# A change to a kernel

A Trainium2 kernel in Tile for eight cores. Each change is traced through the code before it is run; then its result is given, and at the end why.

## The inputs

From the reference program:

~~~python
kernel_name = 'mk_seq_postln_d1_jaxref_r8_14185c'
_drawn_inputs = setup_float32
def setup_float32(seed: int=0):
    np.random.seed(seed)
    _w = jnp.asarray
    def _L0_attn_setup():
        import jax, jax.numpy as jnp
        import numpy as np
        HIDDEN = 256
        NUM_HEADS = 16
        HEAD_SIZE = HIDDEN // NUM_HEADS
        SEQ = 256
        BATCH = 2
        def alibi_causal_bias(seq_len: int, num_heads: int) -> jnp.ndarray:
            i = jnp.arange(seq_len)[:, None]
            j = jnp.arange(seq_len)[None, :]
            dist = -(i - j).astype(jnp.float32)
            causal = jnp.where(j > i, -jnp.inf, 0.0)
            base = jnp.where(j > i, 0.0, dist) + causal
            if num_heads <= 8:
                slopes = jnp.asarray([1.0 / 2 ** k for k in range(num_heads)], jnp.float32)
            else:
                slopes = jnp.asarray([1.0 / 2 ** (k / 2) for k in range(num_heads)], jnp.float32)
            return slopes[None, :, None, None] * dist[None, None] * (j <= i)[None, None] + causal[None, None]
        key = jax.random.key(0)
        ks = jax.random.split(key, 3)
        sd = 1.0 / np.sqrt(HIDDEN)
        return {'x': jax.random.normal(ks[0], (BATCH, SEQ, HIDDEN), jnp.float32), 'Wqkv': jax.random.normal(ks[1], (HIDDEN, 3 * HIDDEN), jnp.float32) * sd, 'bqkv': jnp.zeros((3 * HIDDEN,), jnp.float32), 'Wo': jax.random.normal(ks[2], (HIDDEN, HIDDEN), jnp.float32) * sd, 'bo': jnp.zeros((HIDDEN,), jnp.float32)}
    _L0_attn_in = _L0_attn_setup()
    def _L0_ffn_setup():
        import jax, jax.numpy as jnp
        import numpy as np
        D_MODEL = 256
        D_EXPERT = 1024
        EPS = 1e-08
        def ternary_quant(w):
            scale = jnp.mean(jnp.abs(w)) + EPS
            q = jnp.clip(jnp.round(w / scale), -1.0, 1.0) * scale
            return w + jax.lax.stop_gradient(q - w)
        key = jax.random.key(0)
        k_x, k_up, k_gate, k_down = jax.random.split(key, 4)
        std_in = 1.0 / np.sqrt(D_MODEL)
        std_exp = 1.0 / np.sqrt(D_EXPERT)
        return {'x': jax.random.normal(k_x, (4, 256, D_MODEL), dtype=jnp.float32), 'W_up': jax.random.normal(k_up, (D_EXPERT, D_MODEL), dtype=jnp.float32) * std_in, 'W_gate': jax.random.normal(k_gate, (D_EXPERT, D_MODEL), dtype=jnp.float32) * std_in, 'W_down': jax.random.normal(k_down, (D_MODEL, D_EXPERT), dtype=jnp.float32) * std_exp}
    _L0_ffn_in = _L0_ffn_setup()
    _d = {'L0_attn_x': _L0_attn_in['x'], 'L0_attn_Wqkv': _L0_attn_in['Wqkv'], 'L0_attn_bqkv': _L0_attn_in['bqkv'], 'L0_attn_Wo': _L0_attn_in['Wo'], 'L0_attn_bo': _L0_attn_in['bo'], 'L0_ffn_W_up': _L0_ffn_in['W_up'], 'L0_ffn_W_gate': _L0_ffn_in['W_gate'], 'L0_ffn_W_down': _L0_ffn_in['W_down']}
    _x0 = _d['L0_attn_x']
    _d['L0_attn_x'] = jax.random.normal(jax.random.fold_in(jax.random.key(0), 1), (8, 512, 256), dtype=_x0.dtype)
    del _x0
    return _d
def setup_float32(seed=0):
    import zlib
    import numpy as np
    out = dict(_drawn_inputs(seed))
    spreads = {'L0_attn_bqkv': (0.0, 0.1), 'L0_attn_bo': (0.0, 0.1)}
    factors = {}
    for name, (base, spread) in spreads.items():
        noise = np.random.default_rng([zlib.crc32(name.encode()), seed]).standard_normal(out[name].shape)
        drawn = base * np.exp(spread * noise) if base else spread * noise
        out[name] = jnp.asarray(drawn.astype(out[name].dtype))
    for name, factor in factors.items():
        out[name] = (out[name] * factor).astype(out[name].dtype)
    return out
def setup_inputs():
    return {k: jnp.asarray(v).astype(jnp.bfloat16) for k, v in setup_float32(0).items()}
~~~

## The kernel

This version passes the check below. Lines that stand in the diff are not repeated here, as marked.

~~~python
import ml_dtypes
import numpy as np
import concourse.bass as bass
from concourse import mybir
BF = mybir.dt.bfloat16
F32 = mybir.dt.float32
I32 = mybir.dt.int32
ACT = mybir.ActivationFunctionType
ALU = mybir.AluOpType
AX = mybir.AxisListType
# ... lines 11 to 17 stand in the diff
        "L0_attn_x": (ALL8, None, None),
        "L0_ffn_W_up": (ALL8, None),
        "L0_ffn_W_gate": (ALL8, None),
        "L0_ffn_W_down": (None, ALL8),
    }
def _bf16_parts(v, n):
    parts, rest = [], np.float64(np.float32(v))
    for _ in range(n):
        p = np.float64(np.float32(rest).astype(ml_dtypes.bfloat16))
        parts.append(p)
        rest = rest - p
# ... lines 29 to 55 stand in the diff
        self.deps, self.alloc, self.frees = [d for d in deps if d], alloc, frees
        self.bank = self.start = self.end = None
def plan(ops, banks, hop=0.2, near=0.12, slack=0.05):
    free_at = {}
    pools = {c: {b: 0.0 for b in bs} for c, bs in banks.items()}
    left, order = list(ops), []
    while left:
        best = {}
        for op in left:
            if any(d.end is None for d in op.deps):
                continue
            eng0 = free_at.get(op.eng, 0.0)
            est = max([eng0] + [d.end + (near if d.eng == op.eng else hop) * (d.eng != "pe" or op.eng != "pe") for d in op.deps])
            if op.alloc:
                if not pools[op.alloc]:
                    continue
                est = max(est, min(pools[op.alloc].values()))
            best.setdefault(op.eng, []).append((est, op.prio, op))
        picks = []
        for cands in best.values():
            first = min(c[0] for c in cands)
            picks.append(min((c for c in cands if c[0] <= first + slack), key=lambda c: c[1]))
        est, _, op = min(picks, key=lambda c: (c[0], c[1]))
        if op.alloc:
            pool = pools[op.alloc]
            op.bank = min(pool, key=lambda k: pool[k])
            del pool[op.bank]
        op.start, op.end = est, est + op.cost
        free_at[op.eng] = op.end
        for a in op.frees:
            pools[a.alloc][a.bank] = op.end + hop
        left.remove(op)
        order.append(op)
    return order
def kernel(tc, ins, outs):
    nc = tc.nc
    x, wqkv, bqkv = ins["L0_attn_x"], ins["L0_attn_Wqkv"], ins["L0_attn_bqkv"]
# ... lines 93 to 105 stand in the diff
        const = ctx.enter_context(tc.tile_pool(name="const", bufs=1))
        work = ctx.enter_context(tc.tile_pool(name="work", bufs=2))
        ps = ctx.enter_context(tc.tile_pool(name="ps", bufs=1, space=bass.MemoryType.PSUM))
        flip = [0]
        def nexty():
            flip[0] ^= 1
            return "b5" if flip[0] else "b6"
        x_sb = const.tile([128, NT, D], BF, name="x_sb")
        tab = const.tile([128, 256], BF, name="tab")
        idn, tri = tab[:, 0:128], tab[:, 128:256]
        w_sb = const.tile([128, 2, 768], BF, name="w_sb")
# ... lines 117 to 129 stand in the diff
        v_sb = const.tile([128, NT, NH, 17], BF, name="v_sb")
        xT = const.tile([128, 2, 512], BF, name="xT")
        E = mybir.EngineType
        pre = ctx.enter_context(ExitStack())
        pre.enter_context(tc.manual_schedule(engines={E.PE, E.DVE, E.Activation, E.Pool, E.SP}))
        wq = wqkv[:, :].rearrange("(k p) c -> p k c", p=128)
        nc.sync.dma_start(out=x_sb[:], in_=x[0].rearrange("(t p) d -> p t d", p=128))
        nc.scalar.dma_start(out=w_sb[:, :, 0:512], in_=wq[:, :, 0:512])
# ... lines 138 to 166 stand in the diff
        nc.sync.dma_start(out=wo_sb[:], in_=wo[:, :].rearrange("(k p) c -> p k c", p=128))
        wps = ps.tile([128, 512], F32, name="wps", tag="b7")
        for _ in range(5):
            nc.tensor.matmul(wps[:], lhsT=warm[:, 0:128], rhs=warm[:], start=True, stop=True)
        for half in range(2):
            tp = ps.tile([128, 2, 256], BF, name="tp", tag=nexty())
            for kt in range(2):
                for t in range(2):
                    nc.tensor.transpose(tp[:, kt, t * 128:(t + 1) * 128], x_sb[:, 2 * half + t, kt * 128:(kt + 1) * 128], idn)
# ... lines 176 to 183 stand in the diff
        part = const.tile([128, 3], F32, name="part")
        junk = const.tile([128, 256], BF, name="junk")
        every = const.tile([1, 8, 3], F32, name="every")
        psum_s = const.tile([1, 3], F32, name="psum_s")
        tot = const.tile([128, 3], F32, name="tot")
        scl = const.tile([128, 3], F32, name="scl")
        thr = const.tile([128, 6], F32, name="thr")
        cy = const.tile([128, 2], F32, name="cy")
# ... lines 192 to 201 stand in the diff
        def weight_sums():
            for m in range(3):
                nc.scalar.activation(junk[:], wn[m], ACT.Abs, accum_out=part[:, m:m + 1])
        def weight_totals():
            p3 = ps.tile([1, 3], F32, name="p3", tag=nexty())
            nc.tensor.matmul(p3[:], lhsT=ones_col[:], rhs=part[:], start=True, stop=True)
            nc.vector.tensor_copy(psum_s[:], p3[:])
            with tc.collective(replica_groups=GROUP, shared_outs=[every[:]], sems=1) as cc:
                inc = gather(cc, 0, every[:], psum_s[:])
                spread(1, nc.gpsimd, (2, 3))
                cc.wait_inc(cc.sems[0], inc, acquire=[every[:]])
        def weight_scales():
            p24 = ps.tile([128, 24], F32, name="p24", tag=nexty())
            nc.tensor.matmul(p24[:], lhsT=ones_row[:], rhs=every[:].rearrange("p r f -> p (r f)"), start=True, stop=True)
            nc.vector.tensor_reduce(tot[:], p24[:].rearrange("p (r f) -> p f r", f=3), AX.X, ALU.add)
        def weight_thresholds():
            n = 1.0 / (1024 * 256)
            nc.vector.tensor_scalar(thr[:, 3:6], tot[:], -0.5 * n, -0.5e-8, ALU.mult, ALU.add)
            nc.vector.tensor_scalar(thr[:, 0:3], tot[:], 0.5 * n, 0.5e-8, ALU.mult, ALU.add)
            nc.vector.tensor_scalar(scl[:], tot[:], n, 1e-8, ALU.mult, ALU.add)
        def weight_quant(m):
            nc.vector.tensor_scalar(tern[:, 0, m, :], wn[m], thr[:, m:m + 1], None, ALU.is_gt)
            nc.vector.tensor_scalar(tern[:, 1, m, :], wn[m], thr[:, 3 + m:4 + m], -1.0, ALU.is_lt, ALU.mult)
        def weight_turn(o, m):
            o.tile = ps.tile([128, 256], F32, name="wt", tag="b%d" % o.bank)
# ... lines 227 to 274 stand in the diff
        flag = const.tile([1, 1], I32, name="flag")
        nc.vector.tensor_scalar(flag[:], bnd[:], 4.0 * 72.0, None, ALU.is_gt)
        weight_scales()
# ... lines 278 to 311 stand in the diff
        order = [0, 1, 2, 3]
        x1 = const.tile([128, NT, D], BF, name="x1")
        ob = const.tile([128, NT, D], BF, name="ob")
        incs, ops = {}, []
        def op(*args, **kw):
            ops.append(Op(*args, **kw))
            return ops[-1]
        def bank(o, shape, dtype, name):
            o.tile = ps.tile(shape, dtype, name=name, tag="b%d" % o.bank)
            return o.tile
        def keep_warm(o, n):
            wps = bank(o, [128, 512], F32, "wps")
            for _ in range(n):
                nc.tensor.matmul(wps[:], lhsT=warm[:, 0:128], rhs=warm[:], start=True, stop=True)
        def turned(src, name, prio, dep):
            res = work.tile([128, 2, 128], BF, name=name)
            def turn(o=None):
                pt = bank(tr, [128, 2, 128], BF, "tp2")
                for k in range(2):
                    nc.tensor.transpose(pt[:, k, :], src[:, k * 128:(k + 1) * 128], idn)
            tr = op("pe", 0.14, prio, turn, [dep], alloc="P")
            cp = op("dve", 0.2, prio, lambda: nc.vector.tensor_copy(res[:], tr.tile[:]), [tr], frees=[tr])
            return res, cp
        def norm(y_op, y_ready, res, dst, prio, last):
            st = work.tile([128, 6], F32, name="st")
            mv = work.tile([128, 2], F32, name="mv")
            ve = work.tile([128, 1], F32, name="ve")
            rs = work.tile([128, 1], F32, name="rs")
            if last:
                ready, src, fr = y_ready, (lambda: y_op.tile[:]), [y_op]
            else:
                s = work.tile([128, D], F32, name="s_res")
                ready = op("dve", 0.335, prio, lambda: nc.vector.tensor_tensor(s[:], y_op.tile[:], res, ALU.add), [y_ready], frees=[y_op])
                src, fr = (lambda: s[:]), []
            a = op("dve", 0.335, prio + 0.01, lambda: nc.vector.bn_stats(st[:], src()), [ready])
            a = op("dve", 0.08, prio + 0.02, lambda: nc.vector.bn_aggr(mv[:], st[:]), [a])
            a = op("dve", 0.07, prio + 0.03, lambda: nc.vector.tensor_scalar(ve[:], mv[:, 1:2], 1e-5, None, ALU.add), [a])
            a = op("pool", 0.51, prio + 0.04, lambda: nc.gpsimd.tensor_tensor(rs[:], ve[:], mhalf[:], ALU.pow), [a])
            return op("dve", 0.45 if last else 0.32, prio + 0.05,
                      lambda: nc.vector.tensor_scalar(dst, src(), mv[:, 0:1], rs[:], ALU.subtract, ALU.mult), [a], frees=fr)
        def post(it, o_sb, ready, prio):
            last = it == order[-1]
            y = None
            if last:
# ... lines 356 to 362 stand in the diff
                if not last:
                    bank(y, [128, D], F32, "y")
                for k in range(2):
                    nc.tensor.matmul(y.tile[:], lhsT=oT[:, k, :], rhs=wo_sb[:, k, :], start=k == 0 and not last, stop=k == 1)
            pr = op("pe", 0.27, prio(1), project, [c, y], alloc=None if last else "P")
            y = y or pr
            n1 = norm(y, pr, None if last else xb_t[it], x1[:, it, :], prio(1), last)
            if not last:
                ops[-6].deps.append(xb_op[it])
            else:
                kw = op("pe", 1.6, prio(1) + 0.9, lambda: keep_warm(kw, 6), [pr], alloc="S")
                op("pe", 0.0, prio(1) + 0.91, lambda: None, [kw], frees=[kw])
            xT1, c = turned(x1[:, it, :], "x1T", prio(2), n1)
            hs, ups = [], []
            for half in range(2):
                def up(o, half, which):
                    bank(o, [128, 512], F32, "ug"[which])
                    for e in range(4):
                        for k in range(2):
                            a = (2 * which + k) * 128
                            nc.tensor.matmul(o.tile[:, e * 128:(e + 1) * 128], lhsT=wall[:, half * 4 + e, a:a + 128], rhs=xT1[:, k, :], start=k == 0, stop=k == 1)
                q = prio(3 + (0.01 if last else 1) * half)
                u = op("pe", 0.54, q, None, [c, wall_op], alloc="P")
                g = op("pe", 0.54, q + 0.1, None, [c, wall_op, u], alloc="P")
                u.fn = lambda u=u, half=half: up(u, half, 0)
                g.fn = lambda g=g, half=half: up(g, half, 1)
                ups += [u, g]
                th = work.tile([128, 512], BF, name="th", bufs=4)
                h = work.tile([128, 512], BF, name="h", bufs=4)
                ta = op("act", 0.57, q, lambda th=th, u=u: nc.scalar.activation(th[:], u.tile[:], ACT.Tanh, scale=thr[:, 0:1]), [u])
                if last:
                    gs = work.tile([128, 512], BF, name="gs")
                    hu = work.tile([128, 512], BF, name="hub")
                    ga = op("act", 0.57, q + 0.2, lambda gs=gs, g=g: nc.scalar.activation(gs[:], g.tile[:], ACT.Copy, scale=cy[:, 1:2]), [g], frees=[g])
                    a = op("dve", 0.6, q, lambda hu=hu, th=th, u=u: nc.vector.scalar_tensor_tensor(hu[:], th[:], 1.0, u.tile[:], ALU.add, ALU.mult), [ta], frees=[u])
                    a = op("dve", 0.35, q, lambda h=h, hu=hu, gs=gs: nc.vector.tensor_tensor(h[:], hu[:], gs[:], ALU.mult), [a, ga])
                else:
                    hu = work.tile([128, 512], F32, name="hu", bufs=3)
                    a = op("dve", 0.6, q, lambda hu=hu, th=th, u=u: nc.vector.scalar_tensor_tensor(hu[:], th[:], 1.0, u.tile[:], ALU.add, ALU.mult), [ta], frees=[u])
                    a = op("dve", 0.66, q, lambda h=h, hu=hu, g=g: nc.vector.scalar_tensor_tensor(h[:], hu[:], cy[:, 1:2], g.tile[:], ALU.mult, ALU.mult), [a, g], frees=[g])
                hs.append((h, a))
            def down(half):
                if half == 0:
                    bank(y2, [128, D], F32, "y")
                    if last:
                        nc.tensor.matmul(y2.tile[:], lhsT=idn, rhs=x1[:, it, :], start=True, stop=False)
                for e in range(4):
                    nc.tensor.matmul(y2.tile[:], lhsT=hs[half][0][:, e * 128:(e + 1) * 128], rhs=wall[:, half * 4 + e, 512:768],
                                     start=half == 0 and e == 0 and not last, stop=half == 1 and e == 3)
            y2 = op("pe", 0.54, prio(5), lambda: down(0), [hs[0][1]] + ups, alloc="P")
            d1 = op("pe", 0.54, prio(6), lambda: down(1), [hs[1][1], y2])
            n2 = norm(y2, d1, None if last else x1[:, it, :], ob[:, it, :], prio(6), last)
            def send():
                if last:
                    for n in range(2):
                        incs[it, n] = gather(cc, (it, 5)[n], recv[it][64 * n:64 * n + 64], ob[64 * n:64 * n + 64, it, :])
                else:
                    incs[it] = gather(cc, it, recv[it][:], ob[:, it, :])
            op("pool", 0.1, prio(6) + 0.1, send, [n2])
        steps = [(it, t, jt) for it in order for t in range(4) for jt in range(it + 1)]
        xb_t = {it: xb[:, it, :] for it in order}
        sp = {0: None, 1: None}
        for t in (2, 3):
            sp[t] = op("dve", 1.06, -20 + t, lambda t=t: spread(t, nc.vector))
        def scales():
            nc.vector.tensor_tensor(cy[:, 0:1], thr[:, 0:1], scl[:, 1:2], ALU.mult)
            nc.vector.tensor_tensor(cy[:, 1:2], cy[:, 0:1], scl[:, 2:3], ALU.mult)
        lim = op("dve", 0.25, -18.9, weight_thresholds)
        cps = []
        for m in range(3):
            q = op("dve", 0.4, -17.5 + 0.1 * m, lambda m=m: weight_quant(m), [lim])
            tw = op("pe", 0.28, -30 + 0.1 * m, None, [q], alloc="P")
            tw.fn = lambda tw=tw, m=m: weight_turn(tw, m)
            cps.append(op("act", 0.27, -30 + 0.1 * m, lambda tw=tw, m=m: nc.scalar.copy(mine[:, m * 256:(m + 1) * 256], tw.tile[:]), [tw], frees=[tw]))
        op("dve", 0.3, -10, scales, [lim])
        wsend = op("pool", 0.1, -10, lambda: incs.__setitem__("w", gather(cc, 4, wall[:], mine[:])), cps)
        nop = op("wire", 5.8, 0, lambda: None, [wsend])
        wall_op = op("pool", 0.1, 0, lambda: cc.wait_inc(cc.sems[4], incs["w"], acquire=[wall[:]]), [nop])
        xb_op = {}
        for n, it in enumerate(order[:-1]):
            xb_op[it] = op("pool", 0.65, 4 * n + 3,
# ... lines 444 to 454 stand in the diff
            for r in range(4):
                nc.tensor.matmul(o.tile[:, 4 * t + r, :], lhsT=p[:, r * 128:(r + 1) * 128], rhs=v_sb[:, jt, 4 * t + r, :],
# ... lines 457 to 467 stand in the diff
                e = op("pool", 0.58, b, select, [e])
            first = t == 0 and jt == 0
            c = op("pe", 0.11, b, None, [e, None if first else prev], alloc="O" if first else None)
            if first:
                o = c
            c.fn = lambda o=o, p=p, k=(it, t, jt): context(o, p, *k)
            prev = c
            if t == 3 and jt == it:
                rec = work.tile([128, NH, 1], F32, name="rec")
                o_sb = work.tile([128, NH, HD], BF, name="o_sb")
                def normalise(o=o, rec=rec, o_sb=o_sb):
                    nc.vector.reciprocal(rec[:], o.tile[:, :, 16:17])
                    nc.vector.tensor_tensor(o_sb[:], o.tile[:, :, 0:16], rec[:].to_broadcast([128, NH, HD]), ALU.mult)
                nn = op("dve", 0.62, -70, normalise, [c], frees=[o])
                post(it, o_sb, nn, (lambda k: k - 60) if it == order[-1] else (lambda k, b=b: b + GAMMA * (k + 1)))
        seq = plan(ops, {"S": [0, 1, 2], "O": [7], "P": [3, 4, 5, 6]})
        main = ctx.enter_context(ExitStack())
        main.enter_context(tc.manual_schedule(engines={E.PE, E.DVE, E.Activation, E.Pool}))
        if True:
            for o in seq:
                o.fn()
            for it in order[:-1]:
                cc.wait_inc(cc.sems[it], incs[it], acquire=[recv[it][:]])
            it = order[-1]
            for n in range(2):
                cc.wait_inc(cc.sems[(it, 5)[n]], incs[it, n], acquire=[recv[it][64 * n:64 * n + 64]])
        main.close()
        late.close()
        for n, it in enumerate(order[:-1]):
            eng = nc.sync if n % 2 == 0 else nc.scalar
            eng.dma_start(out=out[:, it * 128:(it + 1) * 128, :].rearrange("r p f -> p r f"), in_=recv[it][:])
        it = order[-1]
        for n in range(2):
            a = it * 128 + 64 * n
            (nc.sync, nc.scalar)[n].dma_start(out=out[:, a:a + 64, :].rearrange("r p f -> p r f"), in_=recv[it][64 * n:64 * n + 64])
~~~

## The check

Each version is built for the chip and then run in the instruction-level simulator with its race detector on. The run must end, and the outputs must be finite and agree with the reference within bounds. A version can fail by a data race, a semaphore race, a deadlock, NaN or inf, wrong values, a read of memory that it has not written, or a refusal by the build. The simulator fills memory that was never written with NaN and refuses most reads of bytes that still belong to an earlier tile. Tile gives a tile its slot at its first write; tiles of one tag take their slots in the order in which the code first writes them, while other ready work may be reordered; a deadlock over slots is found when the kernel is built.

## Change 1, to the kernel above

~~~diff
--- before.py
+++ after.py
@@ -11,7 +11,8 @@
 ALL8 = ("core_a", "core_b", "hbm")
 GROUP = [list(range(8))]
 NH, HD, NT, D = 16, 16, 4, 256
-NMOV, MAXROW = 11, 22
+AUG, GUARD, KROWS = 96, 64, 109
+GROUPS = ((0, 4), (4, 10), (10, 16))
 GAMMA = 4
 def input_shard_spec():
     return {
@@ -29,27 +30,31 @@
     return parts
 def _aug_tables():
     pos = np.arange(512)
-    mov = np.zeros((NMOV, 512), np.float32)
-    mov[0:2] = 1.0
-    mov[2] = pos - 256
+    sub = pos % 128 // 16
+    qa = np.zeros((13, NH, 4, 128), np.float32)
+    ka = np.zeros((13, 3, 512), np.float32)
+    qg = np.zeros((28, 4, 4, 128), np.float32)
+    kg = np.zeros((28, 512), np.float32)
+    ka[0:3] = pos - 256
+    ka[3:9] = 1.0
+    for h in range(NH):
+        slope4 = 4.0 * np.float32(1.0 / 2 ** (h / 2))
+        for k, p in enumerate(_bf16_parts(slope4, 3)):
+            qa[k, h] = p
+        rest = -np.float64(slope4) * (pos - 256)
+        for k in range(3):
+            p = rest.astype(np.float32).astype(ml_dtypes.bfloat16).astype(np.float64)
+            qa[3 + k, h] = p.reshape(4, 128)
+            rest = rest - p
     for c in range(4):
-        mov[3 + c, c * 128:c * 128 + 64] = 1.0
-        mov[7 + c, c * 128 + 64:c * 128 + 128] = 1.0
-    sta = np.zeros((NMOV, 2, 4, 4, 32), np.float32)
-    for h in range(NH):
-        parts = _bf16_parts(4.0 * np.float32(1.0 / 2 ** (h / 2)), 3)
-        t, r = h // 4, h % 4
-        for k in range(3):
-            sta[1, 0, t, r, 16 + k] = parts[k]
-            sta[2, 1, t, r, 16 + k] = 1.0
-            sta[2, 0, t, r, 19 + k] = -1.0
-            sta[1, 1, t, r, 19 + k] = parts[k]
-            sta[1, 1, t, r, MAXROW + k] = 1.0
-        if t == 1:
-            for c in range(4):
-                sta[3 + c, 0, t, r, 25 + c] = -1e30
-                sta[7 + c, 1, t, r, 25 + c] = 1.0
-    return mov.astype(ml_dtypes.bfloat16), sta.reshape(NMOV, 1024)[1:].astype(ml_dtypes.bfloat16)
+        ka[9 + c] = (pos // 128 == c) & (sub >= 4)
+        qa[9 + c, 4:6, c, 0:64] = -1e30
+        for a in range(1, 8):
+            kg[7 * c + a - 1] = (pos // 128 == c) & (sub >= a)
+            qg[7 * c + a - 1, :, c, 0:16 * a] = -1e30
+    bf = lambda v: v.reshape(v.shape[0], -1).astype(ml_dtypes.bfloat16)
+    qa = qa.reshape(13, 4, 4, 4, 128).transpose(0, 1, 3, 2, 4)
+    return bf(qa), bf(ka), bf(qg.transpose(0, 2, 1, 3)), bf(kg)
 class Op:
     def __init__(self, eng, cost, prio, fn, deps=(), alloc=None, frees=()):
         self.eng, self.cost, self.prio, self.fn = eng, cost, prio, fn
@@ -93,13 +98,10 @@
     wo, bo = ins["L0_attn_Wo"], ins["L0_attn_bo"]
     wup, wgate, wdown = ins["L0_ffn_W_up"], ins["L0_ffn_W_gate"], ins["L0_ffn_W_down"]
     out = outs[0]
-    mov_np, sta_np = _aug_tables()
-    mov_d = nc.inline_tensor(mov_np, name="augmov")
-    sta_d = nc.inline_tensor(sta_np, name="augsta")
-    rm_np = np.zeros((128, 8), np.float32)
-    for r in range(4):
-        rm_np[r * 32:(r + 1) * 32, r] = 1.0
-        rm_np[r * 32:r * 32 + 16, 4 + r] = 1.0
+    qa_d, ka_d, qg_d, kg_d = [nc.inline_tensor(v, name=n) for v, n in zip(_aug_tables(), ("augq", "augk", "guardq", "guardk"))]
+    rm_np = np.zeros((128, 6), np.float32)
+    for r in range(6):
+        rm_np[r * 16:r * 16 + 16, r] = 1.0
     rm_d = nc.inline_tensor(rm_np, name="rowmask")
     from contextlib import ExitStack
     with ExitStack() as ctx:
@@ -117,13 +119,15 @@
         wu_n = const.tile([128, 256], BF, name="wu_n")
         wg_n = const.tile([128, 256], BF, name="wg_n")
         wd_n = const.tile([128, 2, 128], BF, name="wd_n")
-        mov = const.tile([128, 512], BF, name="mov")
-        sta = const.tile([128, 1024], BF, name="sta")
-        bvo = const.tile([128, 512], BF, name="bvo")
-        rm = const.tile([128, 8], F32, name="rm")
+        e0 = const.tile([128, 128], BF, name="e0")
+        bvo = const.tile([128, 1024], BF, name="bvo")
+        bcol = const.tile([128, 6], F32, name="bcol")
+        rm = const.tile([128, 6], F32, name="rm")
+        qk = const.tile([128, 3, 2, 512], BF, name="qk")
+        qbd = const.tile([128, 4, NT, 4, 128], BF, name="qbd")
+        am = const.tile([128, 3, 2], F32, name="am")
         wo_sb = const.tile([128, 2, 256], BF, name="wo_sb")
         warm = const.tile([128, 512], BF, name="warm")
-        wp = const.tile([128, 2, 32, 32], BF, name="wp")
         ones_col = const.tile([128, 1], F32, name="ones_col")
         ones_row = const.tile([1, 128], F32, name="ones_row")
         mhalf = const.tile([128, 1], F32, name="mhalf")
@@ -138,29 +142,29 @@
         nc.gpsimd.memset(idn, 1.0)
         nc.gpsimd.affine_select(idn, idn, [[-1, 128]], ALU.is_equal, 0.0, base=0, channel_multiplier=1)
         nc.vector.memset(warm[:], 0.0)
-        nc.vector.memset(sta[:], 0.0)
-        nc.vector.memset(mov[:], 0.0)
-        nc.vector.memset(wp[:, :, :, 16:32], 0.0)
+        nc.vector.memset(bvo[:], 0.0)
+        nc.vector.memset(qk[64:96, 0, 1, :], 0.0)
+        nc.vector.memset(qbd[64:96, 0], 0.0)
+        nc.vector.memset(e0[:], 0.0)
+        nc.vector.memset(e0[0:1, :], 1.0)
+        nc.vector.memset(am[:], 0.0)
         nc.vector.memset(ones_col[:], 1.0)
         nc.vector.memset(ones_row[:], 1.0)
         nc.vector.memset(mhalf[:], -0.5)
-        nc.scalar.dma_start(out=sta[1:NMOV, :], in_=sta_d[:, :])
-        nc.sync.dma_start(out=mov[0:NMOV, :], in_=mov_d[:, :])
-        nc.sync.dma_start(
-            out=sta[0:1, :].rearrange("o (a b) -> o a b", b=32)[:, :, 0:16],
-            in_=bqkv[0:512].rearrange("(o a b) -> o a b", o=1, b=16),
-        )
+        nc.sync.dma_start(out=bvo[0:1, 0:768], in_=bqkv[:].rearrange("(o d) -> o d", o=1))
+        nc.sync.dma_start(out=rm[:], in_=rm_d[:, :])
         nc.scalar.dma_start(out=w_sb[:, :, 512:768], in_=wq[:, :, 512:768])
         nc.sync.dma_start(out=wu_n[:], in_=wup[:, :])
         nc.sync.dma_start(out=wg_n[:], in_=wgate[:, :])
         nc.sync.dma_start(out=wd_n[:], in_=wdown[:, :].rearrange("(k p) e -> p k e", p=128))
-        nc.sync.dma_start(out=rm[:], in_=rm_d[:, :])
-        nc.gpsimd.memset(bvo[:], 0.0)
+        nc.scalar.dma_start(out=qk[AUG:KROWS, :, 1, :], in_=ka_d[:, :].rearrange("p (g i) -> p g i", g=3))
+        nc.scalar.dma_start(out=qk[GUARD:GUARD + 28, 0, 1, :], in_=kg_d[:, :])
+        nc.scalar.dma_start(out=qbd[AUG:KROWS].rearrange("p t a r i -> p (t a r i)"), in_=qa_d[:, :])
+        nc.scalar.dma_start(out=qbd[GUARD:GUARD + 28, 0].rearrange("p a r i -> p (a r i)"), in_=qg_d[:, :])
         nc.gpsimd.memset(v_sb[:, :, :, 16:17], 1.0)
         nc.gpsimd.memset(tri, 0.0)
         nc.gpsimd.affine_select(tri, tri, [[1, 128]], ALU.is_ge, -1e30, base=0, channel_multiplier=-1)
-        nc.gpsimd.dma_start(out=bvo[0:1, 0:256], in_=bqkv[512:768].rearrange("(o d) -> o d", o=1))
-        nc.gpsimd.dma_start(out=bvo[0:1, 256:512], in_=bo[:].rearrange("(o d) -> o d", o=1))
+        nc.gpsimd.dma_start(out=bvo[0:1, 768:1024], in_=bo[:].rearrange("(o d) -> o d", o=1))
         bob = const.tile([128, 256], BF, name="bob")
         xb = const.tile([128, NT, D], F32, name="xb")
         nc.sync.dma_start(out=bob[:], in_=bo[:].partition_broadcast(128))
@@ -176,8 +180,12 @@
             if half:
                 for _ in range(2):
                     nc.tensor.matmul(wps[:], lhsT=warm[:, 0:128], rhs=warm[:], start=True, stop=True)
-                for kt in range(2):
-                    nc.vector.tensor_copy(wp[:, kt, :, 0:16], w_sb[:, kt, 0:512].rearrange("p (a b) -> p a b", b=16))
+                bps = ps.tile([128, 6], F32, name="bps", tag="b4")
+                for g, (h0, _) in enumerate(GROUPS):
+                    for which in range(2):
+                        n, c = 2 * g + which, which * 256
+                        nc.tensor.matmul(bps[0:96, n:n + 1], lhsT=bvo[:, c + 16 * h0:c + 16 * h0 + 96], rhs=e0[:, 0:1], start=True, stop=True)
+                nc.vector.tensor_copy(bcol[0:96, :], bps[0:96, :])
                 nc.vector.tensor_copy(xT[:, :, 256:512], tp[:])
             else:
                 nc.scalar.copy(xT[:, :, 0:256], tp[:])
@@ -192,10 +200,8 @@
         mine = const.tile([128, 768], BF, name="mine")
         tern = const.tile([128, 2, 3, 256], BF, name="tern")
         wall = const.tile([128, 8, 768], BF, name="wall")
-        qk = const.tile([128, 4, 2, 512], BF, name="qk")
-        qbd = const.tile([128, 4, NT, 4, 128], BF, name="qbd")
-        am = const.tile([128, 4, 2], F32, name="am")
-        kT = lambda t, a, b: qk[:, t, 1, a:b]
+        group = lambda h: [g for g, (h0, h1) in enumerate(GROUPS) if h0 <= h < h1][0]
+        rows = lambda g: 16 * (GROUPS[g][1] - GROUPS[g][0])
         wn = (wu_n[:], wg_n[:], wd_n[:].rearrange("p k e -> p (k e)"))
         def gather(cc, n, dst, src):
             return cc.remote_dma_broadcast_einops(dst, src, remote_sem=cc.sems[n], repeat="R p f -> S p R f")
@@ -227,48 +233,45 @@
             for k in range(2):
                 for sgn in range(2):
                     nc.tensor.matmul(o.tile[:, k * 128:(k + 1) * 128], lhsT=tern[:, sgn, m, k * 128:(k + 1) * 128], rhs=idn, start=sgn == 0, stop=sgn == 1)
-        tags = ["b0", "b1", "b2", "b3", "b4", "b7", "b0", "b1"]
-        pqs = {}
-        def project(t):
+        def project(g):
+            n = rows(g)
             for which in range(2):
-                o = which * 512 + t * 128
-                pq = ps.tile([128, 512], F32, name="pq", tag=tags[2 * t + which])
+                pq = ps.tile([128, 512], F32, name="pq", tag=("b0", "b1", "b2", "b3", "b0", "b1")[2 * g + which])
                 for kt in range(2):
-                    a = which * 16 + t * 4
-                    nc.tensor.matmul(pq[:], lhsT=wp[:, kt, a:a + 4, :].rearrange("p a b -> p (a b)"), rhs=xT[:, kt, :], start=kt == 0, stop=False)
-                nc.tensor.matmul(pq[:], lhsT=sta[:, o:o + 128], rhs=mov[:], start=False, stop=True)
-                nc.scalar.copy(qk[:, t, which, :], pq[:])
-        def peak(t):
-            nc.vector.tensor_reduce(am[:, t, :], qk[:, t], AX.X, ALU.max, apply_absolute_value=True)
+                    a = which * 256 + 16 * GROUPS[g][0]
+                    nc.tensor.matmul(pq[0:n, :], lhsT=w_sb[:, kt, a:a + n], rhs=xT[:, kt, :], start=kt == 0, stop=kt == 1)
+                nc.scalar.activation(qk[0:n, g, which, :], pq[0:n, :], ACT.Identity, bias=bcol[0:n, 2 * g + which:2 * g + which + 1])
+        def peak(g):
+            nc.vector.tensor_reduce(am[0:rows(g), g, :], qk[0:rows(g), g], AX.X, ALU.max, apply_absolute_value=True)
         def spread(t, eng, heads=range(4)):
             for r in heads:
-                eng.tensor_scalar(qbd[:, t, :, r, :], qk[:, t, 0, :].rearrange("p (a i) -> p a i", a=NT), rm[:, r:r + 1], None, ALU.mult)
+                g = group(4 * t + r)
+                n, a = rows(g), 4 * t + r - GROUPS[g][0]
+                eng.tensor_scalar(qbd[0:n, t, :, r, :], qk[0:n, g, 0, :].rearrange("p (a i) -> p a i", a=NT), rm[0:n, a:a + 1], None, ALU.mult)
         def values(t):
             pv = ps.tile([128, 256], F32, name="pv", tag=("b2", "b3", "b4", "b7")[t])
-            nc.tensor.matmul(pv[:], lhsT=mov[:, 0:128], rhs=bvo[:, 0:256], start=True, stop=False)
+            nc.tensor.matmul(pv[:], lhsT=e0[:], rhs=bvo[:, 512:768], start=True, stop=False)
             for kt in range(2):
                 nc.tensor.matmul(pv[:], lhsT=xT[:, kt, t * 128:(t + 1) * 128], rhs=w_sb[:, kt, 512:768], start=False, stop=kt == 1)
             nc.scalar.copy(v_sb[:, t, :, 0:16], pv[:].rearrange("p (h d) -> p h d", d=16))
         project(0)
         spread(0, nc.vector)
-        weight_sums()
         project(1)
         peak(0)
         spread(1, nc.gpsimd, (0, 1))
         project(2)
         peak(1)
-        weight_totals()
-        project(3)
-        peak(2)
+        weight_sums()
         for t in range(NT):
             values(t)
-        peak(3)
-        amp = const.tile([128, 4, 1], F32, name="amp")
+        peak(2)
+        weight_totals()
+        amp = const.tile([128, 3, 1], F32, name="amp")
         nc.vector.tensor_tensor(amp[:], am[:, :, 0:1], am[:, :, 1:2], ALU.mult)
-        prod = const.tile([128, 4, 4], F32, name="prod")
-        nc.vector.tensor_tensor(prod[:], amp[:].to_broadcast([128, 4, 4]),
-                                rm[:, 4:8].rearrange("p (o r) -> p o r", o=1).to_broadcast([128, 4, 4]), ALU.mult)
-        pb = ps.tile([1, 16], F32, name="pb", tag="b5")
+        prod = const.tile([128, 3, 6], F32, name="prod")
+        nc.vector.tensor_tensor(prod[:], amp[:].to_broadcast([128, 3, 6]),
+                                rm[:].rearrange("p (o r) -> p o r", o=1).to_broadcast([128, 3, 6]), ALU.mult)
+        pb = ps.tile([1, 18], F32, name="pb", tag="b5")
         nc.tensor.matmul(pb[:], lhsT=ones_col[:], rhs=prod[:].rearrange("p t r -> p (t r)"), start=True, stop=True)
         bnd = const.tile([1, 1], F32, name="bnd")
         nc.vector.tensor_reduce(bnd[:], pb[:], AX.X, ALU.max)
@@ -278,34 +281,39 @@
         pre.close()
         unsafe = nc.values_load(flag[0:1, 0:1], min_val=0, max_val=1)
         with tc.If(unsafe > 0, preferred_fallthrough_block=False):
-            mrow = const.tile([128, 4, 32], BF, name="mrow")
+            spread(2, nc.vector)
+            spread(3, nc.vector)
+            mrow = const.tile([128, 4, KROWS], BF, name="mrow")
+            ks = const.tile([128, 4, 2, 512], BF, name="ks")
             nc.vector.memset(mrow[:], 0.0)
+            for t in range(4):
+                for half in range(2):
+                    nc.vector.tensor_copy(ks[0:KROWS, t, half, :], qk[0:KROWS, group(4 * t + 2 * half), 1, :])
             with tc.For_i(0, 4) as tv:
-                qt = work.tile([128, 512], BF, name="qt")
-                kt = work.tile([128, 512], BF, name="kt")
-                nc.vector.tensor_copy(qt[:], qk[:, bass.ds(tv, 1), 0, :].rearrange("p o i -> p (o i)"))
-                nc.vector.tensor_copy(kt[:], qk[:, bass.ds(tv, 1), 1, :].rearrange("p o i -> p (o i)"))
+                qt = work.tile([128, 2048], BF, name="qt")
+                kt = work.tile([128, 2, 512], BF, name="kt")
+                nc.vector.tensor_copy(qt[0:KROWS, :], qbd[0:KROWS, bass.ds(tv, 1)].rearrange("p o a r i -> p (o a r i)"))
+                nc.vector.tensor_copy(kt[0:KROWS], ks[0:KROWS, bass.ds(tv, 1)].rearrange("p o a i -> p (o a) i"))
                 for it in range(NT):
                     n = (it + 1) * 128
                     mx = work.tile([128, 4], F32, name="mx")
                     for r in range(4):
                         sf = ps.tile([128, 512], F32, name="sf", tag="b%d" % r)
-                        qr = work.tile([128, 128], BF, name="qr")
-                        nc.vector.tensor_scalar(qr[:], qt[:, it * 128:n], rm[:, r:r + 1], None, ALU.mult)
-                        nc.tensor.matmul(sf[:, 0:n], lhsT=qr[:], rhs=kt[:, 0:n], start=True, stop=False)
+                        a = (it * 4 + r) * 128
+                        nc.tensor.matmul(sf[:, 0:n], lhsT=qt[0:KROWS, a:a + 128], rhs=kt[0:KROWS, r // 2, 0:n], start=True, stop=False)
                         nc.tensor.matmul(sf[:, it * 128:n], lhsT=tri, rhs=idn, start=False, stop=True)
                         nc.vector.tensor_reduce(mx[:, r:r + 1], sf[:, 0:n], AX.X, ALU.max)
                     nc.vector.tensor_scalar(mx[:], mx[:], -1.0, None, ALU.mult)
                     for c in range(3):
-                        nc.vector.tensor_copy(mrow[:, :, MAXROW + c], mx[:])
+                        nc.vector.tensor_copy(mrow[:, :, AUG + 6 + c], mx[:])
                         if c < 2:
-                            nc.vector.tensor_tensor(mx[:], mx[:], mrow[:, :, MAXROW + c], ALU.subtract)
-                    mt = ps.tile([128, 128], F32, name="mt", tag=nexty())
-                    nc.tensor.matmul(mt[:], lhsT=mrow[:].rearrange("p a b -> p (a b)"), rhs=idn, start=True, stop=True)
-                    nc.vector.tensor_tensor(qt[:, it * 128:n], mt[:], qt[:, it * 128:n], ALU.add)
-                nc.vector.tensor_copy(qk[:, bass.ds(tv, 1), 0, :].rearrange("p o i -> p (o i)"), qt[:])
-            spread(0, nc.vector)
-            spread(1, nc.vector)
+                            nc.vector.tensor_tensor(mx[:], mx[:], mrow[:, :, AUG + 6 + c], ALU.subtract)
+                    mt = ps.tile([128, 512], F32, name="mt", tag=nexty())
+                    for r in range(4):
+                        nc.tensor.matmul(mt[0:KROWS, r * 128:(r + 1) * 128], lhsT=mrow[:, r, :], rhs=idn, start=True, stop=True)
+                    a = it * 512
+                    nc.vector.tensor_tensor(qt[0:KROWS, a:a + 512], mt[0:KROWS, :], qt[0:KROWS, a:a + 512], ALU.add)
+                nc.vector.tensor_copy(qbd[0:KROWS, bass.ds(tv, 1)].rearrange("p o a r i -> p (o a r i)"), qt[0:KROWS, :])
         recv = [const.tile([128, 8, D], BF, name=f"recv{it}") for it in range(NT)]
         late = ctx.enter_context(ExitStack())
         cc = late.enter_context(tc.collective(replica_groups=GROUP, shared_outs=[wall[:]] + [r[:] for r in recv], sems=6))
@@ -356,7 +364,7 @@
                 def residual():
                     bank(y, [128, D], F32, "y")
                     nc.tensor.matmul(y.tile[:], lhsT=idn, rhs=x_sb[:, it, :], start=True, stop=False)
-                    nc.tensor.matmul(y.tile[:], lhsT=mov[:, 0:128], rhs=bvo[:, 256:512], start=False, stop=False)
+                    nc.tensor.matmul(y.tile[:], lhsT=e0[:], rhs=bvo[:, 768:1024], start=False, stop=False)
                 y = op("pe", 0.27, prio(0) - 0.5, residual, [ready], alloc="P")
             oT, c = turned(o_sb[:].rearrange("p h d -> p (h d)"), "oT", prio(0), ready)
             def project(o=None):
@@ -444,11 +452,9 @@
                            lambda it=it: nc.gpsimd.tensor_tensor(xb[:, it, :], x_sb[:, it, :], bob[:], ALU.add))
         def scores(s, it, t, jt):
             bank(s, [128, 512], F32, "s")
-            mask = jt == it and t == 0
-            nc.tensor.matmul(s.tile[:], lhsT=kT(t, jt * 128, (jt + 1) * 128), rhs=qbd[:, t, it, :, :].rearrange("p r i -> p (r i)"),
-                             start=True, stop=not mask)
-            if mask:
-                nc.tensor.matmul(s.tile[:], lhsT=idn, rhs=tri.rearrange("p (o i) -> p o i", o=1).to_broadcast([128, 4, 128]), start=False, stop=True)
+            for r, n in ((0, 2), (2, 2)) if t == 2 else ((0, 4),):
+                nc.tensor.matmul(s.tile[:, r * 128:(r + n) * 128], lhsT=qk[0:KROWS, group(4 * t + r), 1, jt * 128:(jt + 1) * 128],
+                                 rhs=qbd[0:KROWS, t, it, r:r + n, :].rearrange("p r i -> p (r i)"), start=True, stop=True)
         def context(o, p, it, t, jt):
             if t == 0 and jt == 0:
                 bank(o, [128, NH, 17], F32, "o_ps")
@@ -457,11 +463,11 @@
                                  start=t == 0 and jt == 0 and r == 0, stop=t == 3 and jt == it and r == 3)
         o = None
         for b, (it, t, jt) in enumerate(steps):
-            s = op("pe", 0.53 if jt == it and t == 0 else 0.27, b - 2.2, None, [sp[t]], alloc="S")
+            s = op("pe", 0.3 if t == 2 else 0.27, b - 2.2, None, [sp[t]], alloc="S")
             s.fn = lambda s=s, k=(it, t, jt): scores(s, *k)
             p = work.tile([128, 512], BF, name="p", bufs=10)
             e = op("act", 0.49, b, lambda p=p, s=s: nc.scalar.activation(p[:], s.tile[:], ACT.Exp, scale=0.25), [s], frees=[s])
-            if jt == it and t > 0:
+            if jt == it:
                 def select(p=p):
                     pr = p[:].rearrange("p (r i) -> p r i", r=4)
                     nc.gpsimd.affine_select(pr, pr, [[0, 4], [1, 128]], ALU.is_ge, 0.0, base=0, channel_multiplier=-1)
~~~

### Trace

1. Hunks in order.
 - Constants: `AUG, GUARD, KROWS = 96, 64, 109`, and `GROUPS` of 4, 6 and 6 heads.
 - `_aug_tables` returns four tables: 13x8192, 13x1536, 28x2048 and 28x512.
 - `rm` becomes [128,6].
 - `qk` is now [128,3,2,512]; `qbd`, `am`, `e0`, `bcol` and a wider `bvo` are declared early; `mov`, `sta`, `wp` go.
 - Memsets and DMAs are replaced to match.
 - `bps` (tag b4) turns the bias into columns.
 - `project`, `peak` and `spread` go by group, `project` on b0–b3; `values` still goes by `t`, now with `e0`, on b2, b3, b4, b7.
 - `weight_sums` and `weight_totals` move later; `amp`, `prod`, `pb` are resized.
 - The `If` body is rewritten on `qbd` and `ks`.
 - `residual` uses `e0`; `scores` loses its mask matmul; `select` runs for every diagonal step.

2. Is every row of the 109-row contraction written? On the key side, group 0 rows 0–63 come from `project(0)` (`rows(0)` = 64). Rows 64–95 come from `nc.vector.memset(qk[64:96, 0, 1, :], 0.0)`, then the DMA over 64–91. Groups 1 and 2 get rows 0–95 from `project`. Rows 96–108 of all groups come from `qk[AUG:KROWS, :, 1, :]`. On the query side, `qbd` t=0 has 0–63 from `spread` and 64–95 from memset plus DMA; t=1,2,3 have 0–95 because n=96. Rows 96–108 of every t arrive from `qa_d`. Rows 109–127 are never read: `scores` slices `0:KROWS`. Rows 64–127 of `qk[:,0,0]` are unwritten, but `peak` and `spread` stop at `rows(g)`.

3. Do head indices line up? `a = 4 * t + r - GROUPS[g][0]`: t=0 gives 0–3 in group 0; t=1 gives 0–3 in group 1; t=2 gives 4,5 in group 1 and 0,1 in group 2; t=3 gives 2–5. Mask column a is one on rows 16a–16a+15, the place of that head's slice. `scores` at t=2 splits into (0,2) with group(8)=1 and (2,2) with group(10)=2, each writing 256 columns of one bank, and nothing accumulates across the halves. The second `start=True` clears only bits; the Trainium skill's PSUM page says the data stays.

4. Table layout. `qa` goes from (13,NH,4,128) to (13,t,r,a,i), transposed to (13,t,a,r,i), which is `qbd`'s order. `qg` goes to (28,a,r,i), as `qbd[64:92,0]` wants. The bias: `ka[0:3]`, integers in -256..255, are exact in bf16 and meet three slope parts, while `ka[3:6]` = 1 meets three parts of -slope4(i-256). The sum is slope4(j-i), which `scale=0.25` turns into the ALiBi term. Rows 6–8 of `qa` are zero until the safety path fills them. Correct.

5. Without the triangular matmul, can exp overflow before `select`? Head 0 has slope 1, and 127 would overflow. Guard row 7c+a-1 gives -1e30 where key sub-block ≥ a and i < 16a. For a query in sub-block s and a key in b > s, the row a=b fires; at most seven fire, about -7e30, finite. What is left differs by at most 15. Heads 4 and 5 are cut at 64: 63·0.25 = 15.75. Head 6: 127/8 = 15.9. With the flag's bound of 288/4 = 72 the worst is 87.9, under fp32 exp's limit near 88.7. `select` now covers t=0 under `if jt == it`, and keeps i ≥ j. No inf.

6. Bias columns. `bps[0:96, n]` gets `lhsT=bvo[:, c+16*h0 : +96]`; the last slice is 416:512. Row 0 of `e0` is one and the rest zero, `bvo` likewise is zero below row 0, so column n holds bias. All six columns are written before `tensor_copy(bcol[0:96])`. The ACT bias is [n,1] F32. `values` reads 512:768 and `residual` 768:1024, filled by the sync and gpsimd DMAs after the DVE memset; these are tracked tile accesses.

7. Legality. Memset starts are at partitions 0 and 64. The matmuls in the hunks have K=109 or 128, M up to 128 (`mt` 109) and N≤512. GpSimd `spread` and `select` touch SBUF only. `pb` is [1,18] against rhs [128,18]. The `prod` broadcast from [128,1,6] and [128,3,1] agrees. `am` was zeroed, so group 0's columns 4,5 give zero.

8. Leftover names: `mov`, `sta`, `wp`, `kT`, `MAXROW` and `NMOV` have no remaining printed use. The omission marks are covered by the hunks.

9. Bank order before `main`: b0,b1 / b2,b3 / b0,b1, then values on b2,b3,b4,b7; b4 held `bps`, read by DVE. b7 held `wps`, whose matmuls precede. Bank b5 or b6 goes tp, tp, p3 (b5), pb (b5), p24 (b6). Moving `weight_totals` past `values` leaves `part` written by `weight_sums` first. Could PE at `bps` block its own supplier? It needs `bvo`, whose DMA waits on early DVE memsets; DVE waits for PE only after those. No cycle.

10. Safety branch. `spread(2)` and `spread(3)` now run first, so `qt` reads written rows. `ks` halves match groups. The maxima land in rows 102–104 of `qbd`. The later `sp[2]`, `sp[3]` rewrite rows 0–95 only, so the maxima survive. For these inputs the per-head bound is near 16·3.1·3.1 ≈ 154, below 288, so the branch should not be taken.

11. Does the additional t=0 `select` let `p` (bufs=10) overrun? ACT could run ahead while context waits on bank 7. In the plan, DVE runs lim, spread 2 and three quants, then spread 3, ending near 3.6. Context (0,3) follows at about 5.2, and `normalise` frees bank 7 near 6.1. By then about ten exps have started and four tiles are released: roughly six live, under ten. One more select of 0.58 per `it` adds little. The estimate is rough, but the margin is several tiles.

12. Space: removed about 9.5 KiB, added about 18 KiB (chiefly `ks` 8192 and `qt`); the large tiles listed come to well under 208 KiB.

13. No fault was found. The riskiest access is the 109-row read in `scores`, closed by the two memsets over `64:96` together with the AUG DMAs; next is the plan's new order over `p`. The forecast is that the run ends with matching outputs.

Verdict before the run: it passes the check (chance of passing: 86 in 100).

### Result

The version passed the check.

## Why change 1 passed

A near version read memory that it had not written, or went out of bounds:

~~~text
concourse.bass_interp.WorkerFailure: Worker process crashed during simulation: 1 (exit code 1), 2 (exit code 1), 3 (exit code 1), 4 (exit code 1), 5 (exit code 1), 6 (exit code 1), 7 (exit code 1), 8 (exit code 1)
Worker 1 raised RuntimeError: Attempt to read data for psum tensor bps_178 (id: 4) accessed memory that's partially uninitialized
(The other workers' errors are in this exception's `raised`, and on stderr.)
~~~

From that version to this one:

~~~diff
--- before.py
+++ after.py
@@ -182,8 +182,8 @@
                     nc.tensor.matmul(wps[:], lhsT=warm[:, 0:128], rhs=warm[:], start=True, stop=True)
                 bps = ps.tile([128, 6], F32, name="bps", tag="b4")
-                for g, (h0, h1) in enumerate(GROUPS):
+                for g, (h0, _) in enumerate(GROUPS):
                     for which in range(2):
                         n, c = 2 * g + which, which * 256
-                        nc.tensor.matmul(bps[0:16 * (h1 - h0), n:n + 1], lhsT=bvo[:, c + 16 * h0:c + 16 * h1], rhs=e0[:, 0:1], start=True, stop=True)
+                        nc.tensor.matmul(bps[0:96, n:n + 1], lhsT=bvo[:, c + 16 * h0:c + 16 * h0 + 96], rhs=e0[:, 0:1], start=True, stop=True)
                 nc.vector.tensor_copy(bcol[0:96, :], bps[0:96, :])
                 nc.vector.tensor_copy(xT[:, :, 256:512], tp[:])
~~~

The passing line is `nc.tensor.matmul(bps[0:96, n:n + 1], lhsT=bvo[:, c + 16 * h0:c + 16 * h0 + 96], ...)`, beside a reader of fixed height, `nc.vector.tensor_copy(bcol[0:96, :], bps[0:96, :])`. Six one-column matmuls of 96 rows fill the whole 96 by 6 block.

In the near version the output was `bps[0:16 * (h1 - h0), n:n + 1]`. Groups 1 and 2 have six heads and so 96 rows. Group 0 has four, so columns 0 and 1 got rows 0–63 only, and the copy read rows 64–95 of both unwritten. That fits the message: `bps_178` is "partially uninitialized". The message does not name the reading instruction; it is likely this copy, the only printed read of `bps`.

The rule, that a read may not cover PSUM bytes nobody wrote, comes from the check and the message. The wider slices stay in range: group 0 takes columns 0:96 and 256:352, group 2 takes 160:256 and 416:512.

Group 0's extra rows hold other heads' biases, but `project(0)` uses `bcol[0:n, ...]` with n = 64. So the near version's stale rows would have reached no result on a chip (not run).

The trace in hindsight. The forecast was right. Step 6 decided it: it sets the 96-row writes of all six columns against `tensor_copy(bcol[0:96])`, though it does not remark that group 0 has only 64 head rows, and step 13 ranks another access as riskiest.

Step 11 is false in "Context (0,3) follows at about 5.2" and "frees bank 7 near 6.1". By `plan`'s costs spread 3 ends at 3.57, and at the earliest the score ends at 4.04, exp at 4.73 and `select` at 5.51, so context starts no earlier than 5.71. `normalise` ends no earlier than 6.64 and the bank is free at 6.84. Walked through, `plan` first gives all three S banks to other scores, so score (0,3) starts at 4.42 and bank 7 is free at 7.80. By then fourteen exps have started and four tiles are released, so ten are live, all of `bufs=10`. "Roughly six live, under ten" and "the margin is several tiles" are therefore false too. The order still fits, because `plan` places the next context (7.80) before the fifteenth exp (no earlier than 8.14).

Step 10's 154 is a guess. The pass settles step 11's doubt about `p`: a deadlock over slots would have been found when the kernel was built.

To carry over. When blocks of unequal height are written into one PSUM tile and evacuated by one fixed-height copy, compare the shortest write, column by column, with the rows that the copy reads.
